# A change to a kernel

A Trainium2 kernel in Tile. Each change is traced through the code before it is run; then its result is given, and at the end why.

## The inputs

From the reference program:

~~~python
kernel_name = 'mk_flamingo_gated_d4_seqx_r4_d1a5c8'
~~~

The reference program's inputs, by name, type and shape:

~~~text
x: float32 [2, 1024, 256]
ctx_1024: float32 [2, 64, 256]
fside_BxS2_0: float32 [2, 64]
mask_BxSxS2_ik1: int32 [2, 1024, 64]
g_xattn: float32 [4]
g_ffn: float32 [4]
L0_xattn_Wq: float32 [256, 256]
L0_xattn_Wk: float32 [256, 256]
L0_xattn_Wv: float32 [256, 256]
L0_xattn_Wo: float32 [256, 256]
L0_ffn_Wg: float32 [8, 256]
L0_ffn_W1: float32 [8, 256, 1024]
L0_ffn_b1: float32 [8, 1024]
L0_ffn_W2: float32 [8, 1024, 256]
L0_ffn_b2: float32 [8, 256]
L1_xattn_Wq: float32 [256, 256]
L1_xattn_Wk: float32 [256, 256]
L1_xattn_Wv: float32 [256, 256]
L1_xattn_Wo: float32 [256, 256]
L1_ffn_ln1_w: float32 [256]
L1_ffn_ln2_w: float32 [256]
L1_ffn_Wq: float32 [256, 256]
L1_ffn_bq: float32 [256]
L1_ffn_Wk: float32 [256, 64]
L1_ffn_bk: float32 [64]
L1_ffn_Wv: float32 [256, 64]
L1_ffn_bv: float32 [64]
L1_ffn_qn_w: float32 [16]
L1_ffn_kn_w: float32 [16]
L1_ffn_Wg: float32 [16, 16]
L1_ffn_bg: float32 [16]
L1_ffn_Wo: float32 [256, 256]
L1_ffn_bo: float32 [256]
L1_ffn_Wr: float32 [256, 8]
L1_ffn_br: float32 [8]
L1_ffn_W1: float32 [8, 256, 1024]
L1_ffn_b1: float32 [8, 1024]
L1_ffn_W2: float32 [8, 512, 256]
L1_ffn_b2: float32 [8, 256]
L2_xattn_Wq: float32 [256, 256]
L2_xattn_bq: float32 [256]
L2_xattn_Wk: float32 [256, 256]
L2_xattn_bk: float32 [256]
L2_xattn_Wv: float32 [256, 256]
L2_xattn_bv: float32 [256]
L2_ffn_weight_q: int8 [256, 256]
L2_ffn_weight_scale: float32 [256]
L2_ffn_bias: float32 [256]
L3_xattn_ln_media_w: float32 [256]
L3_xattn_ln_media_b: float32 [256]
L3_xattn_ln_lat_w: float32 [256]
L3_xattn_ln_lat_b: float32 [256]
L3_xattn_Wq: float32 [256, 512]
L3_xattn_Wk: float32 [256, 512]
L3_xattn_Wv: float32 [256, 512]
L3_xattn_Wout: float32 [512, 256]
L3_ffn_gate_w: float32 [16, 256]
L3_ffn_w1: float32 [16, 128, 256]
L3_ffn_w2: float32 [16, 256, 128]
L3_ffn_sfc1: float32 [512, 256]
L3_ffn_sfc2: float32 [512, 256]
L3_ffn_sfc3: float32 [256, 512]
~~~

## The kernel

This version passes the check below. Parts that the changes do not touch are left out, as marked.

~~~python
from contextlib import ExitStack
from functools import partial
import numpy as np
import concourse.bass as bass
import concourse.tile as tile
from concourse import mybir
from concourse.bass import ts
from concourse.masks import make_causal_mask, make_identity, make_upper_triangular
F32 = mybir.dt.float32
BF16 = mybir.dt.bfloat16
F32R = mybir.dt.float32r
I32 = mybir.dt.int32
# ... lines 13 to 15 left out
AX = mybir.AxisListType
P = 128
B, S, D = 2, 1024, 256
T = B * S
NT = T // P
SB = S // P
DC = D // P
L = 64
NG = T // 512
E0, H0 = 8, 1024
C0 = int(round(2 * T * 1.05 / E0))
# ... lines 27 to 32 stand in the diff
MAGIC = 12582912.0
class Net:
    def __init__(self, ctx, tc, a, out):
        self.tc, self.nc, self.a, self.out = tc, tc.nc, a, out
        nc = self.nc
        self.const = ctx.enter_context(tc.tile_pool(name="const", bufs=1))
        self.psum_stack = ctx.enter_context(ExitStack())
        self.psum = None
        self.banks()
        self.dram = ctx.enter_context(tc.tile_pool(name="dram", bufs=1, space=bass.MemoryType.DRAM))
        self.stat = ctx.enter_context(tc.tile_pool(name="stat", bufs=2))
# ... lines 44 to 57 left out
        self.ones = c.tile([P, P], F32, tag="ones", name="ones")
        nc.gpsimd.memset(self.ones, 1.0)
# ... lines 60 to 68 left out
        self.tg = c.tile([P, 8], F32, tag="tg", name="tg")
        nc.scalar.activation(self.tg, g, AF.Tanh)
    def banks(self, s=4, A=2):
        self.psum_stack.close()
        self.nps, self.npA = s, A
        self.psum = self.psum_stack.enter_context(
            self.tc.tile_pool(
                name="psum", bufs=1, space=bass.MemoryType.PSUM, reuse_waits="tile"
            )
        )
    def ps(self, name, dtype=F32):
        return self.psum.tile(
            [P, 512 if dtype == F32 else 1024], dtype, tag="s", name=name, bufs=self.nps
        )
# ... lines 83 to 87 left out
    def evac(self, out, in_):
# ... lines 89 to 114 left out
    def pow_rsqrt(self, out, in_, eps):
        g = self.nc.gpsimd
        g.tensor_scalar(out, in_, eps, None, ALU.add)
        g.tensor_tensor(out, out, self.half.to_broadcast(out.shape), ALU.pow)
# ... lines 119 to 127 left out
        self.nc.scalar.activation(out, in_, AF.Identity, bias=bias, scale=scale)
# ... lines 129 to 141 left out
    def transposed(self, src, dst, n, evac=None):
# ... lines 143 to 154 left out
    def project_T(self, w, xT, dst, scale=None, bias=None, scaled_bias=None):
# ... lines 156 to 188 left out
    def add_gated(self, i, value, gate):
        self.nc.vector.scalar_tensor_tensor(
            self.x[i], value, self.tg[:, gate : gate + 1], self.x[i], ALU.mult, ALU.add
        )
    def first_max(self, pool, v, rev, oh):
        nc = self.nc
        n, e = v.shape[1], v.shape[2]
        mx = pool.tile([P, n], F32, tag="fm_mx", name="fm_mx")
        nc.vector.tensor_reduce(mx, v, AX.X, ALU.max)
        pri = pool.tile([P, n, e], F32, tag="fm_pri", name="fm_pri")
        nc.vector.tensor_tensor(pri, v, mx[:, :, None].to_broadcast([P, n, e]), ALU.is_equal)
        nc.vector.tensor_tensor(pri, pri, rev[:, None, :].to_broadcast([P, n, e]), ALU.mult)
        pm = pool.tile([P, n], F32, tag="fm_pm", name="fm_pm")
        nc.vector.tensor_reduce(pm, pri, AX.X, ALU.max)
        nc.vector.tensor_tensor(oh, pri, pm[:, :, None].to_broadcast([P, n, e]), ALU.is_equal)
        return mx
    def countdown(self, pool, e):
        nc = self.nc
        t = pool.tile([P, e], F32, tag="rev", name="rev")
# ... lines 208 to 253 left out
    def ctx_queries(self, pool, wq, scale, bias=None, away=False):
        xn, xT, qT = {}, {}, {}
# ... lines 256 to 261 left out
            r, m = (self.stat.tile([P, 4], F32, tag=k, name=k) for k in ("r4", "m4"))
# ... lines 263 to 278 left out
    def ctx_tail(self, pool, operands, wo, gate, some=None):
        nc = self.nc
        o, oT = {}, {}
# ... lines 282 to 307 left out
            oT[i] = pool.tile([P, D], F32, tag="oT", name="oT", bufs=3)
# ... lines 309 to 330 left out
            at = pool.tile([P, DC, 2, 4, 2, DC, 2], F32, tag="at", name="at")
# ... lines 332 to 375 left out
                    oT[b] = pool.tile([P, DC, S], F32, tag="oT", name="oT", bufs=2)
# ... lines 377 to 445 left out
    def ctx_attn(self, pool, kbd, vblk, queries, extra, wo, gate, some=None, then=()):
# ... lines 447 to 449 left out
        self.first = []
# ... lines 451 to 472 left out
        def turned(i):
            eT[i] = pool.tile([P, 8, P], F32, tag="eT", name="eT", bufs=3)
            ef = e[i].rearrange("p h l -> p (h l)")
            for k in range(2):
                p = self.ps("et")
                for j in range(4):
                    nc.tensor.transpose(p[:, ts(j, P)], ef[:, ts(4 * k + j, P)], self.ident)
                nc.scalar.copy(eT[i][:, 4 * k : 4 * k + 4, :].rearrange("p j q -> p (j q)"), p)
        tail = self.ctx_tail(
            pool,
            lambda i: [
                (eT[i][:, k, :], vblk[:, i // SB, p].rearrange("p j c -> p (j c)"))
                for p, k in enumerate((0, 1, 4, 5, 2, 3, 6, 7))
            ],
# ... lines 487 to 490 left out
        with tc.manual_schedule(engines={mybir.EngineType.PE}):
# ... lines 492 to 522 left out
    def l1_xattn(self, then):
        nc = self.nc
        with self.tc.tile_pool(name="l1x", bufs=1) as pool:
            wk, wv, wq, wo = (
                self.load_w(pool, f"L1_xattn_W{k}T", D, tag=f"w{k}") for k in "kvqo"
            )
            row = pool.tile([1, B, L], F32, tag="row", name="row")
            nc.sync.dma_start(out=row, in_=self.a["bias_rows"][None, :, :])
            ones = pool.tile([P, P], BF16, tag="ones16", name="ones16")
            nc.gpsimd.memset(ones, 1.0)
            bias = pool.tile([P, B, 8, L], BF16, tag="bias", name="bias")
            nc.gpsimd.memset(bias, 0.0)
            for k in range(3):
                part = pool.tile([1, B, L], BF16, tag=f"part{k}", name=f"part{k}")
                nc.vector.tensor_copy(part, row)
                for b in range(B):
                    nc.vector.tensor_copy(
                        bias[32 * k : 32 * k + 1, b], part[:, b, None, :].to_broadcast([1, 8, L])
                    )
                if k < 2:
                    nc.vector.tensor_tensor(row, row, part, ALU.subtract)
            kbd, vblk = self.ctx_kv(pool, wk, wv)
            def extra(i, s):
                nc.tensor.matmul(
                    s, ones, bias[:, i // SB].rearrange("p h l -> p (h l)"), start=True, stop=False
                )
            return self.ctx_attn(
                pool, kbd, vblk, self.ctx_queries(pool, wq, 0.25, away=True), extra, wo, 1, then=then
            )
    def l2_xattn(self, then):
        nc = self.nc
        with self.tc.tile_pool(name="l2x", bufs=1) as pool:
# ... lines 555 to 580 left out
    def l0(self):
        nc, tc, a = self.nc, self.tc, self.a
        NB = 2 * NT
        tiles = [(r, min(P, CP0 - r)) for r in range(0, CP0, P)]
        NS = E0 * len(tiles)
        hbuf = self.dram.tile([T, D], F32, tag="hbuf0", name="hbuf0")
        ybuf = self.dram.tile([2 * T + NS * P, D], F32, tag="ybuf0", name="ybuf0")
        with ExitStack() as es:
# ... lines 589 to 593 left out
            gi, si = (pool.tile([P, NS], I32, tag=n, name=n) for n in ("gi", "si"))
            count = pool.tile([P, E0], I32, tag="count", name="count")
            lg = pool.tile([P, NT, E0], F32, tag="lg", name="lg")
            with tc.tile_pool(name="l0r", bufs=1) as rp:
                zero = rp.tile([P, 1024], F32, tag="zero", name="zero")
                nc.gpsimd.memset(zero, 0.0)
                flat = ybuf[0 : 2 * T, :].rearrange("r d -> (r d)").rearrange("(k p f) -> k p f", p=P, f=1024)
                def cleared(first):
                    for k in range(flat.shape[0]):
                        self.after(nc.gpsimd.dma_start(out=flat[k], in_=zero), first[-1:])
# ... lines 604 to 613 left out
                    p = self.ps("lg")[:, : 4 * E0].rearrange("p (i e) -> p i e", e=E0)
# ... lines 615 to 622 left out
            wp = es.enter_context(tc.tile_pool(name="l0w", bufs=2))
            with tc.tile_pool(name="l0s", bufs=1) as rp:
                self.l0_route(rp, lg, keep, gi, si, len(tiles), count)
            HC = H0 // P
# ... lines 627 to 632 left out
            W, X = {}, {}
            def fetched(e):
                w1 = wp.tile([P, DC, H0], F32, tag="w1", name="w1")
                nc.sync.dma_start(out=w1, in_=a["L0_ffn_W1"][e].rearrange("(k p) h -> p k h", p=P))
                w2 = wp.tile([P, HC, D], F32, tag="w2", name="w2")
# ... lines 638 to 649 left out
            def turned(e):
                xe = X[e]
                X[e] = xeT = wp.tile([P, DC, CP0], F32, tag="xeT", name="xeT")
                for c in range(DC):
                    t = self.psA("xt")
                    for n, (r, m) in enumerate(tiles):
                        nc.tensor.transpose(
                            t[:, r : r + m], xe[:m, n, ts(c, P)], self.ident[:m, :m]
                        )
                    self.evac(xeT[:, c, :], t[:, :CP0])
# ... lines 660 to 704 left out
                    hT = wp.tile([P, HC, CP0], F32, tag="hT", name="hT")
# ... lines 706 to 717 left out
                    y4 = pool.tile([P, 4, D], F32, tag="y4", name="y4", bufs=4)
# ... lines 719 to 733 left out
    def l0_route(self, pool, lg, keep, gi, si, nt, count):
        nc = self.nc
        NB = 2 * NT
        G = [P, NT, E0]
# ... lines 738 to 746 left out
        rev = self.countdown(pool, E0)
        oh = pool.tile([P, NB, E0], F32, tag="oh", name="oh")
# ... lines 749 to 753 left out
        upper = pool.tile([P, P], F32, tag="upper", name="upper")
        make_upper_triangular(nc, upper, 1.0, diag=False)
        ohf = oh.rearrange("p j e -> p (j e)")
        within = self.ps("within")[:, : NB * E0]
        nc.tensor.matmul(within, upper, ohf, start=True, stop=True)
        total = self.ps("total")[:, : NB * E0]
        nc.tensor.matmul(total, self.ones, ohf, start=True, stop=True)
# ... lines 761 to 764 left out
        sh = 1
        while sh < NB:
            nxt = pool.tile([P, NB, E0], F32, tag=f"acc{sh}", name=f"acc{sh}")
# ... lines 768 to 777 left out
        nc.vector.tensor_reduce(pos, cnt, AX.X, ALU.add)
        nc.vector.tensor_tensor(cnt, oh, rev[:, None, :].to_broadcast([P, NB, E0]), ALU.mult)
        ta = pool.tile([P, NB], F32, tag="slot_a", name="slot_a")
        nc.vector.tensor_reduce(ta, cnt, AX.X, ALU.add)
        nc.vector.tensor_scalar(ta, ta, float(-nt), float(E0 * nt), ALU.mult, ALU.add)
        fp = self.floor128(pool, pos, NB, "fp")
        nc.vector.tensor_tensor(ta, ta, fp, ALU.add)
        b = pool.tile([P, NB], F32, tag="slot_b", name="slot_b")
        nc.vector.scalar_tensor_tensor(b, fp, float(-P), pos, ALU.mult, ALU.add)
        fits = pool.tile([P, NB], F32, tag="fits", name="fits")
        nc.vector.tensor_scalar(fits, pos, float(C0), None, ALU.is_lt)
        nc.vector.tensor_scalar(pos, fits, -1000.0, 1000.0, ALU.mult, ALU.add)
        nc.vector.tensor_tensor(ta, ta, pos, ALU.add)
        gat, sca, _ = self.place(pool, b, ta, E0 * nt, T)
        nc.vector.tensor_copy(gi, gat)
        nc.vector.tensor_copy(si, sca)
        nc.vector.tensor_tensor(keep, keep, fits, ALU.mult)
        nc.vector.tensor_scalar(keep, keep, self.tg[:, 4:5], None, ALU.mult)
    def l1(self):
        tc = self.tc
        with tc.tile_pool(name="l1f", bufs=1, side="right") as pool:
            rows = [
                pool.tile([P, (NQ + NKV) * HD], F32, tag=f"qk{i}", name=f"qk{i}") for i in range(NT)
            ]
# ... lines 802 to 815 stand in the diff
        n = NH * HD
        ln1 = pool.tile([P, DC], F32, tag="ln1", name="ln1")
        nc.sync.dma_start(out=ln1, in_=a["L1_ffn_ln1_w"])
        wqkv = self.load_w(pool, "L1_ffn_Wqkv", 384)
        row = pool.tile([1, 384], F32, tag="bqkv", name="bqkv")
        nc.sync.dma_start(out=row, in_=a["L1_ffn_bqkv"][None, :])
# ... lines 822 to 826 left out
        brow = self.bias_rows(pool, row, 384, "brow")
        ones = keep.tile([P, P], BF16, tag="onesb", name="onesb")
        nc.gpsimd.memset(ones, 1.0)
# ... lines 830 to 835 left out
        kT = keep.tile([P, NKV, T], F32R, tag="kT", name="kT")
# ... lines 837 to 842 left out
        hn, hT, group = {}, {}, {}
# ... lines 844 to 853 left out
        def norm(i):
# ... lines 855 to 866 left out
            for j in range(i - 3, i + 1):
                hn[j] = pool.tile([P, D], F32, tag="hn", name="hn", bufs=4)
                self.scaled(hn[j], self.x[j], r2[:, j : j + 1], off2[:, j : j + 1])
        def turn(i):
            if i % 4 == 3:
                hT[i // 4] = pool.tile([P, DC, 512], F32, tag="hT", name="hT", bufs=2)
                self.transposed(
                    [hn[j] for j in range(i - 3, i + 1)], hT[i // 4], 4,
                    evac=lambda o, p, c: nc.scalar.copy(o, p),
                )
        def qkv(i):
# ... lines 878 to 893 left out
            if i % 4 == 0:
                group["ss"] = pool.tile([P, 4, NH], F32, tag="ssh", name="ssh", bufs=2)
# ... lines 896 to 904 left out
            nc.vector.tensor_reduce(group["ss"][:, i % 4, :], sq, AX.X, ALU.add)
            nc.vector.tensor_tensor(r, r, t, ALU.add)
        def divided(i):
            if i % 4 < 3:
                return
            ss = group["ss"]
            self.rsqrt(ss, ss, 1e-6)
            for j in range(i - 3, i + 1):
                nc.vector.tensor_tensor(
                    rows[j].rearrange("p (h c) -> p h c", c=HD), group[j],
                    ss[:, j % 4, :, None].to_broadcast([P, NH, HD]), ALU.mult,
                )
                nc.gpsimd.tensor_tensor(rows[j][:, NQ * HD :], rows[j][:, NQ * HD :], kw, ALU.mult)
        return dict(
# ... lines 919 to 925 stand in the diff
            pool = es.enter_context(tc.tile_pool(name="l1b", bufs=1))
            qTs = [pool.tile([P, NQ, P], F32R, tag=f"qT{j}", name=f"qT{j}") for j in range(4)]
            pz = pool.tile([P, 1], F32, tag="pz", name="pz")
            nc.vector.memset(pz, 0.0)
            for t in qTs:
                t = t.rearrange("p h q -> p (h q)")
                for j in range(2):
                    nc.scalar.copy(t[64:128, ts(j, 1024)], pz[64:128].to_broadcast([64, 1024]))
            wo = self.load_w(pool, "L1_ffn_Wo", D)
            row = pool.tile([1, D], F32, tag="bo", name="bo")
            nc.sync.dma_start(out=row, in_=a["L1_ffn_bo"][None, :])
# ... lines 937 to 940 left out
            borow = self.bias_rows(pool, row, D, "borow")
            nc.vector.tensor_scalar(bg, bg, 0.5, None, ALU.mult)
            nc.vector.tensor_scalar(wo, wo, 0.5, None, ALU.mult)
            wr = self.load_w(pool, "L1_ffn_Wr", E1)
# ... lines 945 to 950 stand in the diff
            causal = pool.tile([P, P], BF16, tag="causal", name="causal")
            causalT = pool.tile([P, 4, P], BF16, tag="causalT", name="causalT")
            oT = pool.tile([P, DC, T], F32, tag="oT", name="oT")
# ... lines 954 to 960 left out
            ap = es.enter_context(tc.tile_pool(name="l1s", bufs=1))
            def stack(i):
                r = rows[i].rearrange("p (h c) -> p h c", c=HD)
# ... lines 964 to 989 left out
            tail, taken = [], {}
            def greatest(i, qT):
# ... lines 992 to 997 left out
                def step(u, k0, m, h0, nh):
# ... lines 999 to 1017 left out
                    G = ap.tile([P, NQ], F32, tag="G", name="G", bufs=5)
# ... lines 1019 to 1034 left out
                steps = []
# ... lines 1036 to 1056 left out
            def values(i, kt, eT):
# ... lines 1058 to 1069 left out
                nc.scalar.copy(pT, po)
# ... lines 1071 to 1082 left out
                    state["o"] = o
                def back():
                    t = self.ps("ot")
                    for c in range(DC):
                        nc.tensor.transpose(t[:, ts(c, P)], state["o"][:, ts(c, P)], self.ident)
# ... lines 1088 to 1099 stand in the diff
                p = self.ps("wo")
                nc.tensor.matmul(p[:, :D], ones, borow, start=True, stop=False)
                for c in range(DC):
                    nc.tensor.matmul(
                        p[:, :D], oT[:, c, ts(i, P)], wo[:, c, :], start=False, stop=c == DC - 1
                    )
                y = ap.tile([P, D], F32, tag="y", name="y", bufs=2)
                nc.scalar.activation(y, p[:, :D], AF.Identity, bias=front["off"][:, i : i + 1])
                nc.vector.scalar_tensor_tensor(
# ... lines 1109 to 1151 stand in the diff
                qs_, todo, held = {}, [], None
                first = [partial(stack, 0), partial(stack, 1)]
                for f in first:
                    rest.insert(len(qs_) * 3, partial(lambda f, k: qs_.__setitem__(k, f()), f, len(qs_)))
                    qs_[len(qs_)] = None
                for f in rest:
# ... lines 1158 to 1161 left out
                front_done()
                self.banks(s=3, A=0)
                state["pool"] = es.enter_context(tc.tile_pool(name="l1e", bufs=1))
                while tail:
                    tail.pop(0)()
                qs_[AHEAD] = stack(AHEAD)
                for i in range(NT):
                    todo += greatest(i + AHEAD, qs_[i + AHEAD]) if i + AHEAD < NT else []
                    n = i % SB + 1
                    for kt in range(n):
                        eT = scores(i, kt, qs_[i])
                        if kt == n // 2 and i + AHEAD + 1 < NT:
                            qs_[i + AHEAD + 1] = stack(i + AHEAD + 1)
                        m = -(-len(todo) // (n - kt))
# ... lines 1176 to 1183 stand in the diff
                            tail.extend(values(*held))
                        held = (i, kt, eT)
                        for f in now[m // 2 :]:
                            f()
                tail.extend(values(*held))
                while tail:
                    tail.pop(0)()
                while routing:
                    routing.pop(0)()
            self.banks()
    def scattered(self, out, idx, src, before):
        nc, tc = self.nc, self.tc
        ins = nc.gpsimd.indirect_dma_start(
            out=out, out_offset=bass.IndirectOffsetOnAxis(ap=idx, axis=0), in_=src, in_offset=None
        ).ins
        for i in before:
            tc.declare_no_dep(ins, i, reason="rows of their own")
        before.append(ins)
    def after(self, ins, before):
        for i in before:
            self.tc.add_manual_dep(
                ins.ins, i.name,
                mybir.DependencyInfo(mybir.DependencyClass.Sync, mybir.DependencyReason.DATA),
                reason="rows written by each",
            )
    def iota(self, pool, n, step=1, base=0, mult=0, tag="iota"):
        nc = self.nc
        ti = pool.tile([P, n], I32, tag=tag + "i", name=tag + "i")
        nc.gpsimd.iota(ti, pattern=[[step, n]], base=base, channel_multiplier=mult)
        tf = pool.tile([P, n], F32, tag=tag, name=tag)
        nc.vector.tensor_copy(tf, ti)
        return tf
    def floor128(self, pool, v, n, tag):
        nc = self.nc
        f = pool.tile([P, n], F32, tag=tag, name=tag)
        nc.vector.tensor_scalar(f, v, 1.0 / P, 1.0 / 256 - 0.5, ALU.mult, ALU.add)
        nc.vector.tensor_scalar(f, f, MAGIC, None, ALU.add)
        nc.vector.tensor_scalar(f, f, MAGIC, None, ALU.subtract)
        return f
    def sort_tiles(self, pool, oh, ns, rows=None, fill=lambda k: None):
        nc = self.nc
        nb, ne = oh.shape[1], oh.shape[2]
        ohf = oh.rearrange("p j e -> p (j e)")
        upper = pool.tile([P, P], F32, tag="upper", name="upper")
        make_upper_triangular(nc, upper, 1.0, diag=False)
        fill(0)
        within = self.ps("within")[:, : nb * ne]
        nc.tensor.matmul(within, upper, ohf, start=True, stop=True)
        total = self.ps("total")[:, : nb * ne]
        nc.tensor.matmul(total, self.ones, ohf, start=True, stop=True)
        tot = pool.tile([P, nb, ne], F32, tag="tot", name="tot")
        nc.vector.tensor_copy(tot.rearrange("p j e -> p (j e)"), total)
        acc, sh = tot, 1
        while sh < nb:
            nxt = pool.tile([P, nb, ne], F32, tag=f"acc{sh}", name=f"acc{sh}")
            nc.vector.tensor_copy(nxt[:, :sh, :], acc[:, :sh, :])
            nc.vector.tensor_tensor(nxt[:, sh:, :], acc[:, sh:, :], acc[:, : nb - sh, :], ALU.add)
            acc, sh = nxt, sh * 2
# ... lines 1242 to 1248 left out
        n = pool.tile([P, ne], F32, tag="n_e", name="n_e")
        nc.vector.tensor_scalar(n, acc[:, nb - 1, :], float(P - 1), None, ALU.add)
        nt = self.floor128(pool, n, ne, "nt_e")
        end, sh = nt, 1
# ... lines 1253 to 1257 left out
        base = pool.tile([P, ne], F32, tag="base_e", name="base_e")
# ... lines 1259 to 1267 left out
        gat, sca, ia = self.place(pool, b, ta, ns, rows)
        le = pool.tile([P, ns, ne], F32, tag="le", name="le")
# ... lines 1270 to 1273 left out
        ef = pool.tile([P, ns], F32, tag="ef", name="ef")
# ... lines 1275 to 1278 left out
        used = pool.tile([P, 1], I32, tag="used", name="used")
        nc.vector.tensor_copy(used, end[:, ne - 1 : ne])
        return gat, sca, ex, used
    def place(self, pool, b, ta, ns, rows=None):
        nc = self.nc
        nb = b.shape[1]
        ia = self.iota(pool, ns, tag="ia")
# ... lines 1286 to 1299 left out
        jb = self.iota(pool, nb, step=P, tag="jb")
        nc.vector.tensor_tensor(
            ids[:, :, 1, :], oha, jb[:, :, None].to_broadcast([P, nb, ns]), ALU.mult
        )
        at = self.ps("at")[:, : 2 * ns]
        for j in range(nb):
            nc.tensor.matmul(
                at, ohb[:, j, :], ids[:, j].rearrange("p u s -> p (u s)"),
                start=j == 0, stop=j == nb - 1,
            )
        row = pool.tile([P, ns], F32, tag="row", name="row")
        nc.vector.tensor_copy(row, at[:, :ns])
        nc.vector.tensor_tensor(row, row, at[:, ns:], ALU.add)
        none = pool.tile([P, ns], F32, tag="none", name="none")
        nc.vector.tensor_scalar(none, row, 0.0, None, ALU.is_equal)
        nc.vector.tensor_scalar(row, row, -1.0, 0.0, ALU.add, ALU.max)
        gat = pool.tile([P, ns], I32, tag="gat", name="gat")
        if rows is None:
            nc.vector.tensor_copy(gat, row)
        else:
            low = pool.tile([P, ns], F32, tag="low", name="low")
            nc.vector.tensor_scalar(low, row, float(rows), float(-rows), ALU.is_ge, ALU.mult)
            nc.vector.tensor_tensor(gat, low, row, ALU.add)
        own = self.iota(pool, ns, step=P, base=nb * P, mult=1, tag="own")
        nc.vector.tensor_tensor(none, none, own, ALU.mult)
        nc.vector.tensor_tensor(row, row, none, ALU.add)
# ... lines 1326 to 1369 stand in the diff
                    nc.tensor.transpose(t[:, ts(c, P)], G[s][1][:, ts(c, P)], self.ident)
                xT[s] = pool.tile([P, DC, P], F32, tag="xT", name="xT", bufs=2)
                nc.vector.tensor_tensor(
                    xT[s], t[:, :D].rearrange("p (c q) -> p c q", c=DC),
# ... lines 1374 to 1391 stand in the diff
                    nc.vector.tensor_tensor(u[:, h], u[:, h], u[:, H1:], ALU.mult)
            def back(s):
                t = self.ps("at")
                for f in range(FC):
                    nc.tensor.transpose(t[:, ts(f, P)], ub[s][:, ts(f, P)], self.ident)
# ... lines 1397 to 1418 stand in the diff
                        back(s - 1)
                    if s < b:
                        up(s, 0)
                    if s + 1 < b:
# ... lines 1423 to 1444 stand in the diff
        wi = pool.tile([P, DC, D // 4], I32, tag="wi", name="wi")
        nc.sync.dma_start(out=wi, in_=a["L2_ffn_weight_qT"].rearrange("(k p) c -> p k c", p=P))
# ... lines 1447 to 1449 left out
        bias = self.load_bc(pool, "L2_ffn_bias", D)
        for t in (wsc, bias):
            gp.tensor_tensor(t, t, self.tg[:, 6:7].to_broadcast([P, D]), ALU.mult)
# ... lines 1453 to 1461 left out
        row = lambda n, b, dt=F32: pool.tile([P, D], dt, tag=n, name=n, bufs=b)
        def norm(i):
# ... lines 1464 to 1466 left out
            g = slice(i - 3, i + 1)
            self.pow_rsqrt(rstd[:, g], mv[:, g, 1], 1e-5)
# ... lines 1469 to 1525 left out
    def l2_l3_xattn(self, late):
        nc, tc, a = self.nc, self.tc, self.a
        KM = S // P
        with ExitStack() as es:
# ... lines 1530 to 1554 left out
            fp = fs.enter_context(tc.tile_pool(name="l2f", bufs=1, side="right"))
# ... lines 1556 to 1611 left out
        G = S // 256
# ... lines 1613 to 1619 left out
                oT=pool.tile([P, 4, 256], F32, tag="oT", name="oT"),
# ... lines 1621 to 1737 left out
        with self.tc.manual_schedule(engines={mybir.EngineType.PE}):
# ... lines 1739 to 1761 left out
    def l3_ffn(self, w):
        nc, tc = self.nc, self.tc
        SC = S3 // P
        with ExitStack() as es:
            pool = es.enter_context(tc.tile_pool(name="l3f", bufs=1))
            w["w2"] = pool.tile([P, E3, D], F32, tag="w2", name="w2")
            nc.sync.dma_start(out=w["w2"], in_=self.a["L3_ffn_w2T"].rearrange("e h d -> h e d"))
            w["s3"] = self.load_w(pool, "L3_ffn_sfc3T", D)
            xT = pool.tile([P, DC, T], F32, tag="xT", name="xT")
# ... lines 1771 to 1778 left out
            lg = self.ps("lg")[:, : NT * E3].rearrange("p (i e) -> p i e", e=E3)
# ... lines 1780 to 1789 left out
            gi, si, ei = (pool.tile([P, NS], I32, tag=n, name=n) for n in ("gi", "si", "ei"))
            used = pool.tile([P, 1], I32, tag="used", name="used")
            def shared():
                for g in range(NG):
                    hT = pool.tile([P, SC, 512], F32, tag="hT", name="hT", bufs=2)
# ... lines 1795 to 1826 left out
                oh = rp.tile([P, 2 * NT, E3], F32, tag="oh", name="oh")
# ... lines 1828 to 1843 left out
            def gather(s):
                xg = pool.tile([P, D], F32, tag="xg", name="xg", bufs=8)
                nc.gpsimd.indirect_dma_start(
                    out=xg, out_offset=None, in_=hbuf[:, :],
                    in_offset=bass.IndirectOffsetOnAxis(ap=gi[:, s : s + 1], axis=0),
                )
                e = nc.scalar.value_load(ei[0:1, s : s + 1], min_val=0, max_val=E3 - 1)
                w1e = pool.tile([P, DC, H3], F32, tag="w1e", name="w1e", bufs=4)
                nc.scalar.copy(w1e, w["w1"][:, :, bass.ds(e * H3, H3)])
                return s, xg, w1e
# ... lines 1854 to 1874 left out
                yo = pool.tile([P, D], F32, tag="yo", name="yo", bufs=6)
# ... lines 1876 to 1890 left out
                    y4 = pool.tile([P, 4, D], F32, tag="y4", name="y4", bufs=4)
# ... lines 1892 to 1914 left out
        with tc.tile_pool(name="l3w", bufs=1, side="right") as pool:
# ... lines 1916 to 1982 left out
        for k, (shape, dtype) in shapes.items()
# ... lines 1984 to 1994 left out
~~~

## The check

Each version is built for the chip and then run in the instruction-level simulator with its race detector on. The run must end, and the outputs must be finite and agree with the reference within bounds. A version can fail by a data race, a semaphore race, a deadlock, NaN or inf, wrong values, a read of memory that it has not written, or a refusal by the build. The simulator fills memory that was never written with NaN and refuses most reads of bytes that still belong to an earlier tile. Tile gives a tile its slot at its first write; tiles of one tag take their slots in the order in which the code first writes them, while other ready work may be reordered; a deadlock over slots is found when the kernel is built.

## Change 1, to the kernel above

~~~diff
--- before.py
+++ after.py
@@ -27,6 +27,8 @@
 CP0 = 544
 CA0 = 384
 E1, H1 = 8, 512
+NS1 = NT + E1 - 1
+R1 = T * E1 + 8 * P
 NQ, NKV, HD = 16, 4, 16
 E3, H3, S3 = 16, 128, 512
 H3X, D3X = 8, 64
@@ -802,14 +804,27 @@
             ln2 = pool.tile([P, DC], F32, tag="ln2", name="ln2")
             self.nc.sync.dma_start(out=ln2, in_=self.a["L1_ffn_ln2_w"])
             u = [r[:, :D] for r in rows]
-            oh = pool.tile([P, NT, E1], F32, tag="oh1", name="oh1")
-            hbuf = self.dram.tile([T, D], F32, tag="hbuf", name="hbuf")
+            d = dict(
+                slot=pool.tile([P, NT], I32, tag="slot1", name="slot1"),
+                bases=pool.tile([P, 5, E1], F32, tag="bases1", name="bases1"),
+                put=[],
+                x=self.dram.tile([R1, D], F32, tag="xs1", name="xs1"),
+            )
+            zero = pool.tile([P, 1024], F32, tag="zero1", name="zero1")
+            self.nc.gpsimd.memset(zero, 0.0)
+            flat = d["x"].rearrange("r d -> (r d)").rearrange("(k p f) -> k p f", p=P, f=1024)
+            clear = [partial(self.nc.sync.dma_start, out=flat[k], in_=zero) for k in range(flat.shape[0])]
+            def cleared(i):
+                if i > 0:
+                    for _ in range(3):
+                        if clear:
+                            self.after(clear.pop()(), self.first[-1:])
             with tc.tile_pool(name="l1a", bufs=1, side="right") as fp:
                 es = ExitStack()
                 f = self.l1_front(fp, es.enter_context(tc.tile_pool(name="l1q", bufs=1, side="right")), rows)
-                rest = self.l1_xattn(f["steps"])
-                self.l1_attention(u, f, rest, es.close, ln2, oh, hbuf)
-            self.l1_experts(ln2, oh, hbuf)
+                rest = self.l1_xattn(((1, cleared), *f["steps"]))
+                self.l1_attention(u, f, rest, es.close, ln2, d)
+            self.l1_experts(ln2, d)
     def l1_front(self, keep, pool, rows):
         nc, a = self.nc, self.a
         NH = NQ + NKV
@@ -919,7 +934,7 @@
             steps=((0, padded), (6, norm), (7, turn), (11, qkv), (11, divided)), kT=kT, v=v, rows=rows, rstd=rstd,
             off=off, ones=ones,
         )
-    def l1_attention(self, u, front, rest, front_done, ln2, oh, hbuf):
+    def l1_attention(self, u, front, rest, front_done, ln2, d):
         nc, tc, a = self.nc, self.tc, self.a
         kT, v, rows, ones = (front[k] for k in ("kT", "v", "rows", "ones"))
         with ExitStack() as es:
@@ -945,6 +960,11 @@
             nc.vector.tensor_tensor(wr, wr, ln2[:, :, None].to_broadcast([P, DC, E1]), ALU.mult)
             br = self.load_bc(pool, "L1_ffn_br", E1)
             rev = self.countdown(pool, E1)
+            upper = pool.tile([P, P], F32, tag="upper", name="upper")
+            make_upper_triangular(nc, upper, 1.0, diag=False)
+            bases = d["bases"]
+            for e in range(E1):
+                nc.gpsimd.memset(bases[:, 4, e : e + 1], float(e * T))
             ss = pool.tile([P, NT], F32, tag="ss", name="ss")
             identb = pool.tile([P, P], BF16, tag="identb", name="identb")
             nc.vector.tensor_copy(identb, self.ident)
@@ -1088,12 +1108,12 @@
                     nc.scalar.copy(oT[:, :, ts(i, P)], t[:, :D].rearrange("p (c q) -> p c q", c=DC))
                 routing.extend(routed(i))
                 return [turn, back]
-            hn, hT, routing = {}, {}, []
-            def gate(g, c):
-                p = self.ps("gate")
-                o = oT[:, c, ts(g, 512)]
+            hn, hT, oh, routing = {}, {}, {}, []
+            def gate(i, n, c):
+                p = self.ps("gate")[:, : n * P]
+                o = oT[:, c, i * P : (i + n) * P]
                 nc.tensor.matmul(p, wgbd, o, start=True, stop=True)
-                t = ap.tile([P, 512], F32, tag="sg", name="sg", bufs=2)
+                t = ap.tile([P, 512], F32, tag="sg", name="sg", bufs=2)[:, : n * P]
                 nc.scalar.activation(t, p, AF.Tanh, bias=bg, scale=0.5)
                 nc.vector.scalar_tensor_tensor(o, t, 1.0, o, ALU.add, ALU.mult)
             def out(i):
@@ -1109,43 +1129,67 @@
                     u[i], self.x[i], front["rstd"][:, i : i + 1], y, ALU.mult, ALU.add
                 )
                 nc.scalar.activation(y, u[i], AF.Square, scale=D**-0.5, accum_out=ss[:, i : i + 1])
-            def normed(g):
-                t = slice(4 * g, 4 * g + 4)
-                r = ap.tile([P, 4], F32, tag="r4", name="r4", bufs=2)
-                self.pow_rsqrt(r, ss[:, t], 1e-6)
-                for j in range(4):
-                    i = 4 * g + j
-                    hn[i] = ap.tile([P, D], F32, tag="hn", name="hn", bufs=4)
-                    nc.gpsimd.tensor_tensor(hn[i], u[i], r[:, j : j + 1].to_broadcast([P, D]), ALU.mult)
-                    nc.sync.dma_start(out=hbuf[ts(i, P), :], in_=hn[i])
-                for j in range(4):
-                    i = 4 * g + j
-                    nc.gpsimd.tensor_tensor(u[i], u[i], self.tg[:, 5:6].to_broadcast([P, D]), ALU.mult)
-                    nc.gpsimd.tensor_tensor(self.x[i], self.x[i], u[i], ALU.add)
-            def turned(g):
-                hT[g] = ap.tile([P, DC, 512], F32, tag="hT", name="hT")
+            def normed(i, n):
+                r = ap.tile([P, 4], F32, tag="r4", name="r4", bufs=2)[:, :n]
+                self.pow_rsqrt(r, ss[:, i : i + n], 1e-6)
+                for j in range(n):
+                    hn[i + j] = ap.tile([P, D], F32, tag="hn", name="hn", bufs=6)
+                    nc.gpsimd.tensor_tensor(
+                        hn[i + j], u[i + j], r[:, j : j + 1].to_broadcast([P, D]), ALU.mult
+                    )
+            def turned(i, n):
+                hT[i] = ap.tile([P, DC, 512], F32, tag="hT", name="hT")
                 self.transposed(
-                    [hn[4 * g + j] for j in range(4)], hT[g], 4, evac=lambda o, p, c: nc.scalar.copy(o, p)
-                )
-            def chosen(g):
-                lg = self.ps("lg")[:, : 4 * E1].rearrange("p (i e) -> p i e", e=E1)
-                for j in range(4):
+                    [hn[i + j] for j in range(n)], hT[i], n, evac=lambda o, p, c: nc.scalar.copy(o, p)
+                )
+            def chosen(i, n):
+                G = [P, n, E1]
+                lg = self.ps("lg")[:, : n * E1].rearrange("p (i e) -> p i e", e=E1)
+                for j in range(n):
                     for k in range(DC):
                         nc.tensor.matmul(
-                            lg[:, j, :], hT[g][:, k, ts(j, P)], wr[:, k, :],
+                            lg[:, j, :], hT[i][:, k, ts(j, P)], wr[:, k, :],
                             start=k == 0, stop=k == DC - 1,
                         )
-                lb = ap.tile([P, 4, E1], F32, tag="lb", name="lb", bufs=2)
-                nc.vector.tensor_tensor(lb, lg, br[:, None, :].to_broadcast([P, 4, E1]), ALU.add)
-                self.first_max(ap, lb, rev, oh[:, 4 * g : 4 * g + 4, :])
+                lb = ap.tile(G, F32, tag=f"lb{n}", name="lb", bufs=2)
+                nc.vector.tensor_tensor(lb, lg, br[:, None, :].to_broadcast(G), ALU.add)
+                oh[i] = ap.tile(G, F32, tag=f"oh{n}", name="oh", bufs=2)
+                self.first_max(ap, lb, rev, oh[i])
+            def sent(i, n):
+                v = nc.vector
+                q = oh[i].rearrange("p i e -> p (i e)")
+                m = n * E1
+                p = self.ps("count")
+                nc.tensor.matmul(p[:, m : 2 * m], self.ones, q, start=True, stop=True)
+                nc.tensor.matmul(p[:, :m], upper, q, start=True, stop=True)
+                within = p[:, :m].rearrange("p (i e) -> p i e", e=E1)
+                total = p[:, m : 2 * m].rearrange("p (i e) -> p i e", e=E1)
+                v.tensor_copy(bases[:, 0, :], bases[:, 4, :])
+                for j in range(n):
+                    o = bases[:, j + 1 if j + 1 < n else 4, :]
+                    v.tensor_tensor(o, bases[:, j, :], total[:, j, :], ALU.add)
+                at = ap.tile([P, n, E1], F32, tag=f"at{n}", name="at")
+                v.tensor_tensor(at, within, bases[:, :n, :], ALU.add)
+                v.tensor_tensor(at, at, oh[i], ALU.mult)
+                row = ap.tile([P, 4], F32, tag="row", name="row", bufs=2)[:, :n]
+                v.tensor_reduce(row, at, AX.X, ALU.add)
+                v.tensor_copy(d["slot"][:, i : i + n], row)
+                for j in range(n):
+                    self.scattered(d["x"][:, :], d["slot"][:, i + j : i + j + 1], hn[i + j], d["put"])
+                for j in range(n):
+                    k = i + j
+                    nc.gpsimd.tensor_tensor(u[k], u[k], self.tg[:, 5:6].to_broadcast([P, D]), ALU.mult)
+                    nc.gpsimd.tensor_tensor(self.x[k], self.x[k], u[k], ALU.add)
+            few = {3: 4, 7: 4, 11: 4, 13: 2, 14: 1, 15: 1}
             def routed(i):
-                if i % 4 < 3:
+                if i not in few:
                     return []
-                g = i // 4
+                n = few[i]
+                i += 1 - n
                 return (
-                    [partial(gate, g, c) for c in range(DC)]
-                    + [partial(out, i - 3 + j) for j in range(4)]
-                    + [partial(f, g) for f in (normed, turned, chosen)]
+                    [partial(gate, i, n, c) for c in range(DC)]
+                    + [partial(out, i + j) for j in range(n)]
+                    + [partial(f, i, n) for f in (normed, turned, chosen, sent)]
                 )
             AHEAD = 2
             with tc.manual_schedule(engines={mybir.EngineType.PE}):
@@ -1176,8 +1220,9 @@
                         now, todo = todo[:m], todo[m:]
                         for f in now[: m // 2]:
                             f()
-                        if routing and (not tail or len(routing) > 9):
-                            routing.pop(0)()
+                        for _ in range(1 + (i > 13)):
+                            if routing and (not tail or len(routing) > 9):
+                                routing.pop(0)()
                         if tail:
                             tail.pop(0)()
                         if held:
@@ -1326,44 +1371,65 @@
         sca = pool.tile([P, ns], I32, tag="sca", name="sca")
         nc.vector.tensor_copy(sca, row)
         return gat, sca, ia
-    def l1_experts(self, ln2, oh, hbuf):
+    def tile_table(self, pool, nxt, table, used):
+        v = self.nc.vector
+        ns, ne = table.shape[1], nxt.shape[1]
+        ia = self.iota(pool, ns, step=P, tag="ia")
+        ie = self.iota(pool, ne, step=-T, base=P - 1, tag="ie")
+        n = pool.tile([P, ne], F32, tag="n_e", name="n_e")
+        v.tensor_tensor(n, nxt, ie, ALU.add)
+        nt = self.floor128(pool, n, ne, "nt_e")
+        v.tensor_scalar(nt, nt, float(P), None, ALU.mult)
+        end, sh = nt, 1
+        while sh < ne:
+            e2 = pool.tile([P, ne], F32, tag=f"end{sh}", name=f"end{sh}")
+            v.tensor_copy(e2[:, :sh], end[:, :sh])
+            v.tensor_tensor(e2[:, sh:], end[:, sh:], end[:, : ne - sh], ALU.add)
+            end, sh = e2, sh * 2
+        v.tensor_scalar(used, end[:, ne - 1 : ne], 1.0 / P, None, ALU.mult)
+        v.tensor_scalar(nt, nt, -1.0, float(T), ALU.mult, ALU.add)
+        G = [P, ns, ne]
+        le = pool.tile(G, F32, tag="le", name="le")
+        v.tensor_tensor(le, end[:, None, :].to_broadcast(G), ia[:, :, None].to_broadcast(G), ALU.is_le)
+        ef = pool.tile([P, ns, 2], F32, tag="ef", name="ef")
+        v.tensor_reduce(ef[:, :, 0], le, AX.X, ALU.add)
+        v.tensor_tensor(le, le, nt[:, None, :].to_broadcast(G), ALU.mult)
+        v.tensor_reduce(ef[:, :, 1], le, AX.X, ALU.add)
+        v.tensor_scalar(ef[:, :, 0], ef[:, :, 0], float(ne - 1), None, ALU.min)
+        v.tensor_tensor(ef[:, :, 1], ef[:, :, 1], ia, ALU.add)
+        v.tensor_copy(table, ef)
+    def l1_experts(self, ln2, d):
         nc, tc, a = self.nc, self.tc, self.a
         FC = H1 // P
-        NS = NT + E1 - 1
-        ybuf = self.dram.tile([T + NS * P, D], F32, tag="ybuf1", name="ybuf1")
+        NS = NS1
+        HB = 2 * H1 + D
+        E = mybir.EngineType
+        ybuf = self.dram.tile([R1, D], F32, tag="ybuf1", name="ybuf1")
         with ExitStack() as es:
             pool = es.enter_context(tc.tile_pool(name="l1e", bufs=1, reuse_waits="tile"))
-            gi, si, ei = (pool.tile([P, NS], I32, tag=n, name=n) for n in ("gi", "si", "ei"))
+            bias = pool.tile([P, E1, HB], F32, tag="bias", name="bias")
+            for e in range(E1):
+                nc.scalar.dma_start(out=bias[:, e, :], in_=a["L1_ffn_b12"][e].partition_broadcast(P))
+            table = pool.tile([P, NS, 2], I32, tag="table", name="table")
             used = pool.tile([P, 1], I32, tag="used", name="used")
-            w1 = pool.tile([P, DC, E1 * 2 * H1], F32, tag="w1", name="w1")
-            w2 = pool.tile([P, FC, E1 * D], F32, tag="w2", name="w2")
-            for e in range(E1):
-                nc.sync.dma_start(
-                    out=w1[:, :, ts(e, 2 * H1)], in_=a["L1_ffn_W1"][e].rearrange("(k p) h -> p k h", p=P)
-                )
-            for e in range(E1):
-                nc.sync.dma_start(
-                    out=w2[:, :, ts(e, D)], in_=a["L1_ffn_W2"][e].rearrange("(k p) d -> p k d", p=P)
-                )
-            with tc.tile_pool(name="l1r", bufs=1) as rp:
-                order = self.sort_tiles(rp, oh, NS)
-                for o, v in zip((gi, si, ei, used), order):
-                    nc.vector.tensor_copy(o, v)
-            pool = es.enter_context(tc.tile_pool(name="l1t", bufs=1))
+            self.tile_table(pool, d["bases"][:, 4, :], table, used)
             wrote = []
             def gather(s):
+                e = nc.values_load(table[0:1, s, 0:1], engines=[E.SP, E.DVE], min_val=0, max_val=E1 - 1)
+                r = nc.values_load(table[0:1, s, 1:2], engines=[E.SP, E.Pool], min_val=0, max_val=R1 - P)
                 xg = pool.tile([P, D], F32, tag="xg", name="xg", bufs=4)
-                nc.gpsimd.indirect_dma_start(
-                    out=xg, out_offset=None, in_=hbuf[:, :],
-                    in_offset=bass.IndirectOffsetOnAxis(ap=gi[:, s : s + 1], axis=0),
-                )
-                bt = pool.tile([P, 2 * H1 + D], F32, tag="bt", name="bt", bufs=4)
-                nc.gpsimd.indirect_dma_start(
-                    out=bt, out_offset=None, in_=a["L1_ffn_b12"],
-                    in_offset=bass.IndirectOffsetOnAxis(ap=ei[:, s : s + 1], axis=0),
-                )
-                return s, xg, bt
-            G, xT, ub, aT, reg, ups = {}, {}, {}, {}, {}, {}
+                self.after(nc.sync.dma_start(out=xg, in_=d["x"][bass.ds(r, P), :]), d["put"])
+                w1 = pool.tile([P, DC, 2 * H1], F32, tag="w1", name="w1", bufs=4)
+                nc.sync.dma_start(
+                    out=w1, in_=a["L1_ffn_W1"][bass.ds(e, 1)].rearrange("e (k p) h -> p (e k) h", p=P)
+                )
+                w2 = pool.tile([P, FC, D], F32, tag="w2", name="w2", bufs=4)
+                nc.sync.dma_start(
+                    out=w2, in_=a["L1_ffn_W2"][bass.ds(e, 1)].rearrange("e (k p) d -> p (e k) d", p=P)
+                )
+                return e, xg, w1, w2, r
+            G, xT, ub, aT, ups = {}, {}, {}, {}, {}
+            bf = bias.rearrange("p e n -> p (e n)")
             def turn(s):
                 t = self.ps("xt")
                 for c in range(DC):
@@ -1374,18 +1440,16 @@
                     ln2[:, :, None].to_broadcast([P, DC, P]), ALU.mult,
                 )
             def up(s, w):
-                bt = G[s][2]
+                e, w1 = G[s][0], G[s][2]
                 if w:
-                    reg[s] = nc.tensor.value_load(ei[0:1, s : s + 1], min_val=0, max_val=E1 - 1)
                     ups[s] = self.psA("up")
                     ub[s] = pool.tile([P, 2 * H1], F32, tag="ub", name="ub", bufs=2)
                 p, u, h = ups[s], ub[s], slice(w * H1, (w + 1) * H1)
                 for k in range(DC):
                     nc.tensor.matmul(
-                        p[:, h], xT[s][:, k, :], w1[:, k, bass.ds(reg[s] * (2 * H1) + w * H1, H1)],
-                        start=k == 0, stop=k == DC - 1,
-                    )
-                nc.vector.tensor_tensor(u[:, h], p[:, h], bt[:, h], ALU.add)
+                        p[:, h], xT[s][:, k, :], w1[:, k, h], start=k == 0, stop=k == DC - 1
+                    )
+                nc.vector.tensor_tensor(u[:, h], p[:, h], bf[:, bass.ds(e * HB + w * H1, H1)], ALU.add)
                 if w:
                     nc.scalar.activation(u[:, h], u[:, h], AF.Sigmoid)
                 else:
@@ -1397,22 +1461,23 @@
                 aT[s] = pool.tile([P, FC, P], F32, tag="aT", name="aT", bufs=2)
                 nc.scalar.copy(aT[s].rearrange("p f q -> p (f q)"), t)
             def down(s):
+                e, _, _, w2, r = G[s]
                 y = self.ps("y")
                 for f in range(FC):
                     nc.tensor.matmul(
-                        y[:, :D], aT[s][:, f, :], w2[:, f, bass.ds(reg[s] * D, D)],
-                        start=f == 0, stop=f == FC - 1,
+                        y[:, :D], aT[s][:, f, :], w2[:, f, :], start=f == 0, stop=f == FC - 1
                     )
                 yo = pool.tile([P, D], F32, tag="yo", name="yo", bufs=3)
-                nc.vector.tensor_tensor(yo, y[:, :D], G[s][2][:, 2 * H1 :], ALU.add)
-                self.scattered(ybuf[:, :], si[:, s : s + 1], yo, wrote)
+                nc.vector.tensor_tensor(yo, y[:, :D], bf[:, bass.ds(e * HB + 2 * H1, D)], ALU.add)
+                ins = nc.gpsimd.dma_start(out=ybuf[bass.ds(r, P), :], in_=yo).ins
+                for i in wrote:
+                    tc.declare_no_dep(ins, i, reason="rows of their own")
+                wrote.append(ins)
             def tiles(a, b):
-                for s in range(a, min(a + 2, b)):
+                for s in range(a, min(a + 3, b)):
                     G[s] = gather(s)
                 turn(a)
                 for s in range(a, b + 1):
-                    if s + 2 < b:
-                        G[s + 2] = gather(s + 2)
                     if s < b:
                         up(s, 1)
                     if s > a:
@@ -1423,22 +1488,24 @@
                         turn(s + 1)
                     if s > a:
                         down(s - 1)
+                    if s + 3 < b:
+                        G[s + 3] = gather(s + 3)
             most = NT + E1 // 2 - 1
             n = nc.values_load(used[0:1, 0:1], min_val=NT, max_val=NS)
             with tc.manual_schedule(engines={mybir.EngineType.PE}):
                 tiles(0, most)
                 with tc.If(n > most):
                     tiles(most, NS)
-            for g in range(NG):
-                y4 = pool.tile([P, 4, D], F32, tag="y4", name="y4", bufs=2)
+            for i in range(NT):
+                y = pool.tile([P, D], F32, tag="back", name="back", bufs=8)
                 self.after(
-                    nc.sync.dma_start(
-                        out=y4, in_=ybuf[g * 512 : (g + 1) * 512, :].rearrange("(n p) d -> p n d", p=P)
+                    nc.gpsimd.indirect_dma_start(
+                        out=y, out_offset=None, in_=ybuf[:, :],
+                        in_offset=bass.IndirectOffsetOnAxis(ap=d["slot"][:, i : i + 1], axis=0),
                     ),
                     wrote,
                 )
-                for t in range(4):
-                    self.add_gated(4 * g + t, y4[:, t, :], 5)
+                self.add_gated(i, y, 5)
     def l2_ffn(self, pool, lw, zT):
         nc, a = self.nc, self.a
         gp = nc.gpsimd
~~~

### Trace

1. Hunks in order.
 - Constants: NS1 = 23, R1 = 17408.
 - `l1`: `slot1`, `bases1`, a DRAM tile `x` of [17408, 256], `zero1`, 34 clears, a `cleared` step; `oh1` and `hbuf` go.
 - `l1_attention`: `upper`, memsets of `bases[:, 4]`; `gate`, `normed`, `turned`, `chosen` take (i, n); new `sent`; new groups in `routed`; pop pacing.
 - `tile_table` replaces `sort_tiles` here.
 - `l1_experts`: resident bias, per-tile w1/w2 loads through registers, block writes to `ybuf`, and gathered rows at the end.

2. Clearing. 17408 × 256 = 4456448 elements, and 4456448 / (128 × 1024) = 34 chunks exactly. `cleared` issues three per call for i > 0, so twelve calls finish it; NT − 1 = 15 are available if the step is driven over all tiles as `qkv` must be. The driving loop and the appends to `self.first` are left out. An empty `self.first[-1:]` would only drop a pacing edge. Every clear is traced before the first scatter.

3. Groups. `few` gives (0,4), (4,4), (8,4), (12,2), (14,1), (15,1): all 16 tiles once. `routed(i)` is called in `back`, after the copy into `oT`, so `gate` reads columns already written. A full group queues 2 + 4 + 4 = 10 steps; leftovers drain in `while routing`, so none is lost.

4. `hn` has 6 slots. The second group's writes come after the first group's `sent` in the FIFO list, so the slots they need wait only on scatters and transposes written earlier. No cycle. The old `hbuf` store is replaced by the scatter as reader of `hn`. The multiply of `u` by the gate now stands after `normed` has read `u`, a tracked write-after-read.

5. `turned` with n = 2 or 1: would a whole-bank copy read unwritten columns? The body of `transposed` is left out; n is an explicit argument, and `chosen` reads only `ts(j, P)` for j < n. Nothing printed shows a fault.

6. `sent`, n = 4, m = 32. One bank: totals in columns 32:64, ranks in 0:32, each one matmul with start. The second start clears bits of the bank; the Trainium skill's PSUM page says bits are cleared and not data, so the totals survive. The DVE reads follow both matmuls, and Tile serialises same-bank pairs of two engines. Each DVE op has one PSUM input.

7. `bases`. n = 4: row 0 copies row 4, then rows 1, 2, 3 and 4 take running sums. n = 2: rows 1 and 4. n = 1: row 4 = row 0 + total. `at` uses rows 0..n−1, and strict `upper` counts earlier partitions. A slot is e·2048 + rank, at most 16383: exact in fp32, inside 17408, unique.

8. Scatter against clear: could a later scatter lose its edge to the clears through `declare_no_dep`? That call names only earlier scatters. If Tile keeps only the first scatter as last writer, the first still waits for the clears on the Pool sequencer before issue, and later ones are issued behind it unless reordered. The gathers carry an edge to every entry of `d["put"]`, so all scatters have landed before a block is read.

9. `tile_table`. n = count + 127, since ie = 127 − 2048e cancels the base. `floor128` gives the tile count; nt = 128 × tiles, and end is its prefix sum through end1, end2, end4. Only afterwards is `nt` turned into 2048 − 128·tiles. For tile s, `le` marks finished experts: column 0 is their number, column 1 is 2048·e + 128·(s − tiles before). An empty expert is skipped correctly. Past the end: 16384 + 128·(s − used), at most 16384 + 7·128 = 17280 = R1 − P, which meets `max_val`. Those rows are cleared, hence finite. Used tiles are at most 16 + 7 = 23.

10. Does a tail block run into the next expert? Counts are at most 2048 = 16 × 128, so a rounded block ends within its region. Tail rows are zeros from the clears, and the `ybuf` blocks are disjoint; the declared independence is true.

11. Weight buffers: tiles 0..2 first, then 3 at the end of trip 0. At the end of trip 1 tile 4 needs slot 0, and `down(0)` precedes it in the same trip. At s = 19 `down(18)` is done, and the If branch's 19, 20, 21 reuse the slots of 15, 16, 17. No slot cycle.

12. Shapes: W1 `(e k)` merges strides 262144 = 2 × 131072; W2 131072 = 4 × 32768. The bias slice ends at 7·1280 + 1280 = 10240. `e` is loaded on SP and DVE, where it is used; `r` on SP and Pool likewise. `nc.values_load` already appears for `used`.

13. Return: rows at `slot` lie in executed tiles, since `If(n > most)` covers the remainder. `after(..., wrote)` orders the gathers behind every block write, and `add_gated` sums the same term as before.

14. Space. Experts: bias 40960 + w1 32768 + w2 16384 replaces 65536 + 32768 + bt 20480, so it shrinks. The attention phase grows by about 7 KiB (zero 4096, hn 2048, upper 512, small tiles); its total cannot be formed.

15. No fault follows from a printed line. The riskiest new access is the register-addressed read of `d["x"]`, closed by `self.after(..., d["put"])`, with the bound of 17280 met exactly. Residual doubts are SBUF in the attention phase and the hidden body of `transposed`. A pass is expected.

Verdict before the run: it passes the check (chance of passing: 77 in 100).

### Result

The version read memory that it had not written, or went out of bounds.

~~~text
RuntimeError: Attempt to read data for sbuf tensor oT_4281 (id: 664) accessed memory that's potentially conflicting with
  - qT_3224 (line 277, 
~~~

## Trying a fix

A read of `oT_4281` met bytes still owned by `qT_3224`, created at line 277; the rest is cut. It is likely the `[P, DC, T]` tile of `l1_attention`, laid over the finished cross-attention pool. `routing.extend(routed(i))` stands beside `back`, not inside it, so `values` queues `gate` while `turn` and `back` are still in `tail`. The loop pops `routing` before `tail` once `len(routing) > 9`. A group used to be 2 + 4 + 3 = 9 steps, so only older groups passed that test. The added `sent` makes it 10, so `gate(0, 4, 0)` reads the columns of tile 3 before `back` copies them. A repair must emit a group's `gate` after its last copy. Moving the extend into `back` does so for every length; raising the 9 would tie safety to the count again.

~~~diff
--- before.py
+++ after.py
@@ -1107,5 +1107,5 @@
                         nc.tensor.transpose(t[:, ts(c, P)], state["o"][:, ts(c, P)], self.ident)
                     nc.scalar.copy(oT[:, :, ts(i, P)], t[:, :D].rearrange("p (c q) -> p c q", c=DC))
-                routing.extend(routed(i))
+                    routing.extend(routed(i))
                 return [turn, back]
             hn, hT, oh, routing = {}, {}, {}, []
~~~

Each group now enters `routing` only after `back` has traced the last of its copies into `oT`, and the `turn` and `back` steps keep their order in `tail`, so every `gate` has a tracked writer whatever the length. The two closing drains still run everything, `tail` before `routing`. Some steps move a few trips later, with no new tiles. The remaining risk is a fault that the early stop hid: the scatters, the register-addressed block reads or the gathers back from `ybuf`. Chance of passing: 77 in 100.

The patched version passed the check.

The pass confirms that it is enough to queue `gate` behind the last copy into `oT`; the patched version was not run on a chip. The patch cures the fault: `back` itself now queues the group. Nothing of the change is given up, though some steps may be emitted a few trips later. The tie of `qT_3224` to bytes later under `oT` rests partly on left-out lines and stays likely.

## Why change 1 failed

The rule comes from the code: a reader may be emitted only after its writer, and `values` emits nothing of `back`. Before the change, inside the loop, only `not tail or len(routing) > 9` kept that order, because the newest group never held more than 9 steps. A chip would be harmed (not run): `gate` would scale stale bytes, and `back` would then overwrite them with ungated values, so tile 3's first chunk would miss its gate.

The trace in hindsight. Step 3 went wrong. It says "`routed(i)` is called in `back`, after the copy into `oT`, so `gate` reads columns already written". The indentation puts the call in `values`, level with `return [turn, back]`; placement in `back` was assumed, and the patched version is what makes it true.

The same step counted 2 + 4 + 4 = 10 correctly but never set it against the printed limit of 9. Step 1 named the pop pacing, but no step traced it. Running the trip after `values(*held)` for tile 3 would have shown the order.

Step 4's claim about FIFO order holds, but only within `routing`; it gives no order against `tail`. Step 15's "No fault follows from a printed line" is false. The byte counts of step 14 and the slot arithmetic of step 7 recount correctly.

Step 9's end bound is one block too high: `s` is at most 22 and at least 16 tiles are used, so a spare block starts at 16384 + 6·128 = 17152 at most. Step 15's "met exactly" is therefore false as well; both slips are harmless, since 17152 lies inside `max_val`.

To carry over. When a change adds a step to a queue whose draining depends on a length threshold, recount the queue against that threshold. Check by indentation whether the consumers are queued before their producer has been emitted.
